# A change to a kernel

A Trainium2 kernel in Tile for eight cores. Each change is traced through the code before it is run; then its result is given, and at the end why.

## The inputs

From the reference program:

~~~python
kernel_name = 'mk_adj_resnorm_d2_adj_256_554312'
~~~

The reference program's inputs, by name, type and shape, before any split over the cores:

~~~text
x: bfloat16 [128, 128, 256]
adj: bfloat16 [128, 128, 128]
L0_gnn_W_t: bfloat16 [256, 256]
L0_gnn_b_t: bfloat16 [256]
L0_gnn_W_h: bfloat16 [256, 256]
L0_gnn_theta: bfloat16 [256, 256]
L1_gnn_w_se: bfloat16 [3, 256]
L1_gnn_b_se: bfloat16 [3]
L1_gnn_conv1_w: bfloat16 [256, 256, 1]
L1_gnn_bn1_g: bfloat16 [256]
L1_gnn_bn1_b: bfloat16 [256]
L1_gnn_bn1_m: bfloat16 [256]
L1_gnn_bn1_v: bfloat16 [256]
L1_gnn_conv2_w: bfloat16 [256, 256, 17]
L1_gnn_bn2_g: bfloat16 [256]
L1_gnn_bn2_b: bfloat16 [256]
L1_gnn_bn2_m: bfloat16 [256]
L1_gnn_bn2_v: bfloat16 [256]
L1_gnn_w_msg: bfloat16 [256, 256]
L1_gnn_b_msg: bfloat16 [256]
L1_gnn_w_ih: bfloat16 [768, 512]
L1_gnn_b_ih: bfloat16 [768]
L1_gnn_w_hh: bfloat16 [768, 256]
L1_gnn_b_hh: bfloat16 [768]
~~~

## The kernel

This version passes the check below.

~~~python
from types import SimpleNamespace
import concourse.bass as bass
from concourse import mybir
from concourse.libnrt import PhysicalAddress, logical_to_physical_core_id
from concourse.masks import make_identity
from concourse.replica_groups import get_dma_mask_from_physical
BF = mybir.dt.bfloat16
F32 = mybir.dt.float32
ACT = mybir.ActivationFunctionType
ALU = mybir.AluOpType
AX = mybir.AxisListType
PSB = {"A": 3, "X": 1, "Y": 1, "Z": 1, "B": 2}
G = 4
NG = 4
DEL = 0.25
EPS = 1e-5
def input_shard_spec():
    ax = ("core_a", "core_b", "hbm")
    return {
        "x": (ax, None, None), "adj": (ax, None, None),
        "L1_gnn_conv2_w": (None, "hbm", None),
        "L1_gnn_w_ih": (ax, None), "L1_gnn_w_hh": (ax, None),
    }
def kernel(tc, ins, outs):
    nc = tc.nc
    V, S, P, T, SY = nc.vector, nc.scalar, nc.gpsimd, nc.tensor, nc.sync
    out = outs[0][:, :, :]
    I = {k: v[tuple(slice(None) for _ in v.shape)] for k, v in ins.items()}
    with (
        tc.sbuf_pool(name="const", bufs=1) as cp,
        tc.sbuf_pool(name="work", bufs=2) as wp,
        tc.sbuf_pool(name="small", bufs=3) as sp,
        tc.psum_pool(name="ps", bufs=1) as pp,
    ):
        def psf(name="pf", tag="A"):
            return pp.tile([128, 512], F32, tag=tag, name=name, bufs=PSB[tag])
        def psb(name="pb", tag="A"):
            return pp.tile([128, 1024], BF, tag=tag, name=name, bufs=PSB[tag])
        nat = tc.sbuf_pool(name="nat", bufs=1)
        np_ = nat.__enter__()
        RW = cp.tile([128, 8, 1088], BF, name="RW")
        SW = cp.tile([128, 8, 1280], BF, name="SW")
        W16 = cp.tile([128, 2, 256], BF, name="W16")
        GWr = np_.tile([128, 8, 576], BF, name="GWr")
        GW = cp.tile([128, 6, 768], BF, name="GW")
        land = [nc.dram_tensor(f"land{g}", [7, 128, G * 256], BF)[:, :, :] for g in range(NG - 1)]
        lands = [cp.tile([128, 7, 2, 256], BF, name=f"lands{h}") for h in range(2)]
        spid = S.partition_id()
        vpid = V.partition_id()
        xg, ag = [], []
        for g in range(NG):
            xg.append(cp.tile([128, G, 256], BF, name=f"x{g}"))
            ag.append(cp.tile([128, G, 128], BF, name=f"adj{g}"))
        def load_group(g, q=SY):
            q.dma_start(out=xg[g][:], in_=I["x"][g * G:(g + 1) * G].rearrange("b n d -> n b d"))
            q.dma_start(out=ag[g][:], in_=I["adj"][g * G:(g + 1) * G].rearrange("b n m -> n b m"))
        w2n = np_.tile([128, 2, 128 * 17], BF, name="w2n")
        thWh = cp.tile([128, 2, 512], BF, name="thWh")
        Wt = cp.tile([128, 2, 256], BF, name="Wt")
        gwn = np_.tile([96, 768], BF, name="gwn")
        w1n = np_.tile([128, 2, 256], BF, name="w1n")
        wmn = np_.tile([128, 2, 256], BF, name="wmn")
        wsn = np_.tile([128, 256], BF, name="wsn")
        btr = cp.tile([128, 256], BF, name="btr")
        ones0 = cp.tile([128, 128], BF, name="ones0")
        onec = cp.tile([128, 1], BF, name="onec")
        negdel = cp.tile([128, 1], BF, name="negdel")
        halfneg = cp.tile([128, 16], F32, name="halfneg")
        ident = cp.tile([128, 128], BF, name="ident")
        bse = cp.tile([3, 1], BF, name="bse")
        vec = {}
        def loadvec(q, nm, n):
            t = cp.tile([128, n], BF, name="v_" + nm)
            q.dma_start(out=t[:], in_=I["L1_gnn_" + nm].rearrange("(j p) -> p j", p=128))
            vec[nm] = t
        V.memset(btr[:], 0.0)
        V.memset(onec[:], 1.0)
        V.memset(ones0[:], 0.0)
        V.memset(ones0[0:1, :], 1.0)
        V.memset(negdel[:], -DEL)
        posdel = cp.tile([128, 1], F32, name="posdel")
        V.memset(posdel[:], DEL)
        V.memset(wsn[:], 0.0)
        V.memset(halfneg[:], -0.5)
        make_identity(nc, ident[:])
        SY.dma_start(out=xg[0][:], in_=I["x"][0:G].rearrange("b n d -> n b d"))
        S.dma_start(out=ag[0][:], in_=I["adj"][0:G].rearrange("b n m -> n b m"))
        SY.dma_start(out=thWh[:, :, 0:256], in_=I["L0_gnn_theta"].rearrange("(k p) e -> p k e", p=128))
        S.dma_start(out=thWh[:, :, 256:512], in_=I["L0_gnn_W_h"].rearrange("(k p) e -> p k e", p=128))
        SY.dma_start(out=wmn[:], in_=I["L1_gnn_w_msg"].rearrange("(j p) c -> p j c", p=128))
        for nm in ("bn1_v", "bn1_g", "bn1_m", "bn1_b"):
            loadvec(P, nm, 2)
        loadvec(P, "b_hh", 6)
        loadvec(SY, "b_msg", 2)
        SY.dma_start(out=Wt[:], in_=I["L0_gnn_W_t"].rearrange("(k p) e -> p k e", p=128))
        SY.dma_start(out=w2n[:, 0], in_=I["L1_gnn_conv2_w"][0:128].rearrange("o c t -> o (c t)"))
        SY.dma_start(out=btr[0:1, :], in_=I["L0_gnn_b_t"].unsqueeze(0))
        SY.dma_start(out=wsn[0:3, :], in_=I["L1_gnn_w_se"])
        SY.dma_start(out=bse[:], in_=I["L1_gnn_b_se"].unsqueeze(1))
        SY.dma_start(out=w2n[:, 1], in_=I["L1_gnn_conv2_w"][128:256].rearrange("o c t -> o (c t)"))
        load_group(1)
        SY.dma_start(out=w1n[:], in_=I["L1_gnn_conv1_w"].rearrange("(j p) c t -> p j (c t)", p=128))
        SY.dma_start(out=gwn[:, 0:512], in_=I["L1_gnn_w_ih"][:, :])
        SY.dma_start(out=gwn[:, 512:768], in_=I["L1_gnn_w_hh"][:, :])
        for nm in ("bn2_v", "bn2_g", "bn2_m", "bn2_b"):
            loadvec(SY, nm, 2)
        loadvec(SY, "b_ih", 6)
        def rsqrt(dst, src, n):
            P.tensor_tensor(out=dst, in0=src, in1=halfneg[:, 0:n], op=ALU.pow)
        cc_ctx = tc.collective(replica_groups=[list(range(8))], shared_outs=[RW[:], SW[:], GWr[:], lands[0][:], lands[1][:]] + land, sems=4 + NG)
        cc = cc_ctx.__enter__()
        SL = "R p f -> S p R f"
        phs, Ut, UT1, UT2 = [], [], [], []
        for i in range(2):
            t = cp.tile([128, 2, G, 4, 38], BF, name=f"ph{i}")
            V.memset(t[:].rearrange("p k b f n -> p (k b f) n")[:, :, 0:2], 0.0)
            V.memset(t[:].rearrange("p k b f n -> p (k b f) n")[:, :, 34:38], 0.0)
            phs.append(t)
            t = cp.tile([128, G, 128], BF, name=f"Ut{i}")
            V.memset(t[:], 0.0)
            V.memset(t[:, :, 5:7], 1.0)
            V.memset(t[:, :, 35:37], 1.0)
            Ut.append(t)
            t = cp.tile([128, 512], BF, name=f"UT1{i}")
            V.memset(t[:], 0.0)
            UT1.append(t)
            t = cp.tile([128, 512], BF, name=f"UT2{i}")
            V.memset(t[:], 0.0)
            UT2.append(t)
        K = tc.keep_in_program_order
        w2r = np_.tile([128, 2, 5, 128], BF, name="w2r")
        why = "the index is below 8, so its half is below 4"
        vtap = nc.s_assert_within(vpid >> 1, 0, 3, skip_runtime_bounds_check_because=why) * 4
        scol = nc.s_assert_within(spid >> 1, 0, 3, skip_runtime_bounds_check_because=why) * 64
        def pick_taps(ob):
            wv = w2n[:].rearrange("p k (c t) -> p k t c", t=17)
            V.tensor_copy(out=w2r[:, ob, 0:4], in_=wv[:, ob, bass.ds(vtap, 4)])
            V.tensor_copy(out=w2r[:, ob, 4], in_=wv[:, ob, 16])
        def share_raw():
            rw = np_.tile([128, 1088], BF, name="rw")
            pt, p16 = psb("w2p"), psb("w16")
            for ob in range(2):
                for t in range(4):
                    T.transpose(pt[:, t * 256 + ob * 128:t * 256 + (ob + 1) * 128], w2r[:, ob, t], ident[:])
                T.transpose(p16[:, ob * 128:(ob + 1) * 128], w2r[:, ob, 4], ident[:])
            S.copy(out=rw[:, 0:1024], in_=pt[:])
            S.copy(out=rw[:, 1024:1088], in_=p16[:, bass.ds(scol, 64)])
            return cc.remote_dma_broadcast_einops(RW[:], rw[:], remote_sem=cc.sems[0], repeat=SL)
        def share_sums():
            sw = np_.tile([128, 1280], BF, name="sw")
            for i, qs in enumerate((((0, 2), (1, 3)), ((0, 1), (2, 3)), ((0, 1, 2, 3),))):
                pq = psf("sums", "XYZ"[i])
                for q, taps in enumerate(qs):
                    for ob in range(2):
                        for t in taps:
                            T.matmul(pq[:, q * 256 + ob * 128:q * 256 + (ob + 1) * 128], lhsT=w2r[:, ob, t], rhs=ident[:], start=t == taps[0], stop=t == taps[-1])
                n = len(qs) * 256
                S.copy(out=sw[:, i * 512:i * 512 + n], in_=pq[:, 0:n])
            cc.remote_dma_broadcast_einops(SW[:], sw[:], remote_sem=cc.sems[1], repeat=SL)
        def share_gru():
            pt = psb("gwp", "B")
            for k in range(6):
                K(T.transpose(pt[:, k * 96:(k + 1) * 96], gwn[:, k * 128:(k + 1) * 128], ident[0:96, 0:96]))
            gw = np_.tile([128, 576], BF, name="gw")
            K(S.copy(out=gw[:], in_=pt[:, 0:576]))
            cc.remote_dma_broadcast_einops(GWr[:], gw[:], remote_sem=cc.sems[2], repeat=SL)
        def share_wait(inc):
            cc.wait_inc(cc.sems[0], inc, acquire=[RW[:]], expected_ns=6500)
            cc.wait_inc(cc.sems[1], inc, acquire=[SW[:]], expected_ns=7000)
            cc.wait_inc(cc.sems[2], inc, acquire=[GWr[:]], expected_ns=7000)
        def merge_tap16():
            K(S.copy(out=W16[:].rearrange("p k (v o) -> p k v o", v=4),
                   in_=RW[:, :, 1024:1088].rearrange("p (v k) o -> p k v o", k=2)))
        def merge_weights():
            for k in range(6):
                K(P.tensor_copy(out=GW[:, k].rearrange("p (r o) -> p r o", r=8), in_=GWr[:, :, k * 96:(k + 1) * 96]))
        def rawW(t, kb, ob):
            if t == 16:
                return W16[:, kb, ob * 128:(ob + 1) * 128]
            o = (t % 4) * 256 + ob * 128
            return RW[:, (t // 4) * 2 + kb, o:o + 128]
        def sumW(q, v, kb, ob):
            if v == 4:
                return rawW(16, kb, ob)
            return SW[:, 2 * v + kb, q * 256 + ob * 128:q * 256 + (ob + 1) * 128]
        def gruW(k, j):
            return GW[:, k, j * 128:(j + 1) * 128]
        sc, bb = {}, {}
        b1 = cp.tile([128, 2], F32, name="b1")
        b2 = cp.tile([128, 2], F32, name="b2")
        w1T = cp.tile([128, 2, 256], BF, name="w1T")
        wmT = cp.tile([128, 2, 256], BF, name="wmT")
        wsT = cp.tile([128, 2, 128], BF, name="wsT")
        def bn_consts(k):
            ve = cp.tile([128, 2], F32, name="ve" + k)
            K(P.tensor_scalar(out=ve[:], in0=vec[f"bn{k}_v"][:], scalar1=EPS, scalar2=None, op0=ALU.add))
            rs = cp.tile([128, 2], F32, name="rs" + k)
            rsqrt(rs[:], ve[:], 2)
            sc[k] = cp.tile([128, 2], F32, name="sc" + k)
            P.tensor_tensor(out=sc[k][:], in0=rs[:], in1=vec[f"bn{k}_g"][:], op=ALU.mult)
            t1 = cp.tile([128, 2], F32, name="t1" + k)
            P.tensor_tensor(out=t1[:], in0=sc[k][:], in1=vec[f"bn{k}_m"][:], op=ALU.mult)
            bb[k] = cp.tile([128, 2], F32, name="bb" + k)
            P.tensor_tensor(out=bb[k][:], in0=vec[f"bn{k}_b"][:], in1=t1[:], op=ALU.subtract)
        def fold_biases():
            def fold_bias(w, bias_ap, n, e):
                npart = w.shape[0]
                sm = sp.tile([npart, n], F32, tag="fsm", name="fsm")
                be = sp.tile([npart, n], F32, tag="fbe", name="fbe")
                be2 = sp.tile([npart, n], F32, tag="fbe2", name="fbe2")
                e.tensor_reduce(out=sm[:], in_=w, axis=AX.X, op=ALU.add)
                e.tensor_scalar(out=be[:], in0=sm[:], scalar1=-DEL, scalar2=None, op0=ALU.mult)
                e.tensor_tensor(out=be2[:], in0=be[:], in1=bias_ap, op=ALU.add)
                for q in range(n):
                    e.tensor_scalar(out=be[:, q:q + 1], in0=be2[:, q:q + 1], scalar1=1.0 / (256 * DEL), scalar2=None, op0=ALU.mult)
                    e.tensor_scalar(out=w[:, q], in0=w[:, q], scalar1=be[:, q:q + 1], scalar2=None, op0=ALU.add)
            return (lambda: fold_bias(wmn[:], vec["b_msg"][:], 2, V)), (lambda: fold_bias(wsn[0:3].unsqueeze(1), bse[:], 1, V))
        def transposes(srcs, dst_flat, tag="B"):
            pt = psb("wtp", tag)
            for q, s_ in enumerate(srcs):
                T.transpose(pt[:, q * 128:(q + 1) * 128], s_, ident[:])
            S.copy(out=dst_flat, in_=pt[:, 0:len(srcs) * 128])
        def conv1_weights():
            transposes([w1n[:, ob, kb * 128:(kb + 1) * 128] for kb in range(2) for ob in range(2)],
                       w1T[:].rearrange("p k o -> p (k o)"))
            pw = psf("w1s", "Z")
            for ob in range(2):
                for kb in range(2):
                    T.matmul(pw[:, ob:ob + 1], lhsT=w1T[:, kb, ob * 128:(ob + 1) * 128], rhs=negdel[:], start=kb == 0, stop=kb == 1)
            return pw
        def conv1_bias(pw):
            V.tensor_tensor(out=b1[:], in0=pw[:, 0:2], in1=sc["1"][:], op=ALU.mult)
            V.tensor_tensor(out=b1[:], in0=b1[:], in1=bb["1"][:], op=ALU.add)
        def conv2_bias():
            bn_consts("2")
            P.tensor_scalar(out=b2[:], in0=bb["2"][:], scalar1=DEL, scalar2=None, op0=ALU.subtract)
        def msg_weights():
            transposes([wmn[:, ob, kb * 128:(kb + 1) * 128] for kb in range(2) for ob in range(2)],
                       wmT[:].rearrange("p k o -> p (k o)"))
            transposes([wsn[:, kb * 128:(kb + 1) * 128] for kb in range(2)], wsT[:].rearrange("p k o -> p (k o)"))
        brz = cp.tile([128, 4], F32, name="brz")
        bhn = cp.tile([128, 2], F32, name="bhn")
        hbhn = cp.tile([128, 2], F32, name="hbhn")
        bin_ = cp.tile([128, 2], F32, name="bin")
        def gru_bias():
            pw = psf("hhs", "B")
            for j in range(6):
                for kb in range(2):
                    T.matmul(pw[:, j:j + 1], lhsT=gruW(4 + kb, j), rhs=negdel[:], start=kb == 0, stop=kb == 1)
            bs_ = sp.tile([128, 6], F32, tag="bsum", name="bsum")
            V.tensor_tensor(out=bs_[:], in0=pw[:, 0:6], in1=vec["b_hh"][:], op=ALU.add)
            V.tensor_copy(out=bhn[:], in_=bs_[:, 4:6])
            V.tensor_scalar(out=hbhn[:], in0=bs_[:, 4:6], scalar1=0.5, scalar2=None, op0=ALU.mult)
            K(V.tensor_copy(out=bin_[:], in_=vec["b_ih"][:, 4:6]))
            V.tensor_tensor(out=brz[:], in0=bs_[:, 0:4], in1=vec["b_ih"][:, 0:4], op=ALU.add)
            V.tensor_scalar(out=brz[:], in0=brz[:], scalar1=0.5, scalar2=None, op0=ALU.mult)
        def norm_coeffs(mv, eps):
            rs = sp.tile([128, G], F32, tag="rs", name="rs")
            ve = sp.tile([128, G], F32, tag="ve", name="ve")
            V.tensor_scalar(out=ve[:], in0=mv[:, :, 1], scalar1=eps, scalar2=None, op0=ALU.add)
            rsqrt(rs[:], ve[:], G)
            nb = sp.tile([128, G], F32, tag="nb", name="nb")
            V.scalar_tensor_tensor(out=nb[:], in0=mv[:, :, 0], scalar=-1.0, in1=rs[:], op0=ALU.mult, op1=ALU.mult)
            return rs, nb
        def stageL0(g):
            start = g < 2
            x, a = xg[g], ag[g]
            fl = lambda t: t[:].rearrange("p b d -> p (b d)")
            xT = wp.tile([128, 2, 512], BF, tag="xT", name="xT")
            aT = wp.tile([128, 512], BF, tag="aT", name="aT", bufs=4)
            dege = sp.tile([128, G], F32, tag="dege", name="dege")
            nrm = sp.tile([128, G], F32, tag="nrm", name="nrm")
            fs = wp.tile([128, G, 256], BF, tag="fs", name="fs")
            het = wp.tile([128, G, 256], BF, tag="het", name="het")
            tg = wp.tile([128, G, 256], BF, tag="tg", name="tg")
            gate = wp.tile([128, G, 256], BF, tag="gate", name="gate")
            s1 = wp.tile([128, G, 256], BF, tag="s1", name="s1")
            h2 = lambda t, h: t[:, 2 * h:2 * h + 2].rearrange("p b d -> p (b d)")
            m = SimpleNamespace(x=x, aT=aT, het=het, gate=gate, s1=s1)
            def turn_x():
                pt = psb("xTp", "B")
                for kb in range(2):
                    for b in range(G):
                        T.transpose(pt[:, kb * 512 + b * 128:kb * 512 + (b + 1) * 128], x[:, b, kb * 128:(kb + 1) * 128], ident[:])
                S.copy(out=xT[:].rearrange("p k n -> p (k n)"), in_=pt[:])
            def turn_a():
                pt = psb("aTp", "B")
                for b in range(G):
                    T.transpose(pt[:, b * 128:(b + 1) * 128], a[:, b], ident[:])
                S.copy(out=aT[:], in_=pt[:, 0:512])
            def degrees():
                if start:
                    deg = sp.tile([128, G], F32, tag="degs", name="degs")
                    V.tensor_reduce(out=deg[:], in_=a[:], axis=AX.X, op=ALU.add)
                    src = deg[:]
                else:
                    pdeg = psf("deg", "B")
                    for b in range(G):
                        T.matmul(pdeg[:, b:b + 1], lhsT=aT[:, b * 128:(b + 1) * 128], rhs=onec[:], start=True, stop=True)
                    src = pdeg[:, 0:G]
                V.tensor_scalar(out=dege[:], in0=src, scalar1=1e-6, scalar2=None, op0=ALU.add)
            def norms():
                rsqrt(nrm[:], dege[:], G)
            def theta_wh(b, het_on_v=False):
                pf = psf("fh")
                for kb in range(2):
                    T.matmul(pf[:], lhsT=xT[:, kb, b * 128:(b + 1) * 128], rhs=thWh[:, kb], start=kb == 0, stop=kb == 1)
                S.activation(out=fs[:, b], in_=pf[:, 0:256], func=ACT.Copy, scale=nrm[:, b:b + 1])
                if het_on_v:
                    V.tensor_copy(out=het[:, b], in_=pf[:, 256:512])
                else:
                    S.copy(out=het[:, b], in_=pf[:, 256:512])
            def gates(h):
                pg = psf("gate", "XY"[h] if start else "A")
                for q in range(2):
                    b = 2 * h + q
                    dst = pg[:, q * 256:(q + 1) * 256]
                    for kb in range(2):
                        T.matmul(dst, lhsT=xT[:, kb, b * 128:(b + 1) * 128], rhs=Wt[:, kb], start=kb == 0, stop=False)
                    T.matmul(dst, lhsT=ones0[:], rhs=btr[:], start=False, stop=True)
                S.activation(out=h2(tg, h), in_=pg[:], func=ACT.Tanh, scale=0.5)
            def gate_half(h):
                V.tensor_scalar(out=h2(gate, h), in0=h2(tg, h), scalar1=0.5, scalar2=0.5, op0=ALU.mult, op1=ALU.add)
            def fhom(h):
                ph = psf("fhom", "Z" if start and h == 0 else "A")
                for q in range(2):
                    b = 2 * h + q
                    T.matmul(ph[:, q * 256:(q + 1) * 256], lhsT=aT[:, b * 128:(b + 1) * 128], rhs=fs[:, b], start=True, stop=True)
                return ph
            def mix(h, ph, qs=(0, 1)):
                for q in qs:
                    b = 2 * h + q
                    V.scalar_tensor_tensor(out=s1[:, b], in0=ph[:, q * 256:(q + 1) * 256], scalar=nrm[:, b:b + 1], in1=het[:, b], op0=ALU.mult, op1=ALU.subtract)
            def front():
                turn_x()
                turn_a()
                degrees()
                norms()
                for b in range(G):
                    theta_wh(b)
                gates(0)
                gates(1)
                V.tensor_scalar(out=fl(gate), in0=fl(tg), scalar1=0.5, scalar2=0.5, op0=ALU.mult, op1=ALU.add)
                for h in range(2):
                    mix(h, fhom(h))
            m.turn_x, m.turn_a, m.degrees, m.norms, m.theta_wh, m.gates, m.gate_half = turn_x, turn_a, degrees, norms, theta_wh, gates, gate_half
            m.fhom, m.mix, m.front = fhom, mix, front
            return m
        def stageL0b(g, m):
            x, aT, het, gate, s1 = m.x, m.aT, m.het, m.gate, m.s1
            h2 = lambda t, h: t[:, 2 * h:2 * h + 2].rearrange("p b d -> p (b d)")
            u1 = wp.tile([128, G, 256], BF, tag="tg", name="u1")
            o = wp.tile([128, G, 256], BF, tag="o", name="o")
            om = wp.tile([128, G, 256], BF, tag="gate", name="om")
            ee = wp.tile([128, G, 256], BF, tag="het", name="ee")
            rl = wp.tile([128, G, 256], BF, tag="s1", name="rl")
            qq = wp.tile([128, G, 256], BF, tag="tg", name="qq")
            yy = wp.tile([128, G, 256], BF, tag="fs", name="yy")
            x1 = wp.tile([128, G, 256], BF, tag="x1", name="x1")
            mv = sp.tile([128, G, 2], F32, tag="mv", name="mv")
            rs = sp.tile([128, G], F32, tag="rs", name="rs")
            x1T = wp.tile([128, 2, 512], BF, tag="x1T", name="x1T", bufs=4)
            n = SimpleNamespace()
            def elu_a(h):
                V.tensor_tensor(out=h2(u1, h), in0=h2(gate, h), in1=h2(s1, h), op=ALU.mult)
            def elu_b(h):
                V.tensor_tensor(out=h2(o, h), in0=h2(u1, h), in1=h2(het, h), op=ALU.add)
            def elu_c(h):
                V.tensor_scalar(out=h2(om, h), in0=h2(o, h), scalar1=0.0, scalar2=None, op0=ALU.min)
                S.activation(out=h2(ee, h), in_=h2(om, h), func=ACT.Exp)
                V.tensor_scalar(out=h2(rl, h), in0=h2(o, h), scalar1=0.0, scalar2=None, op0=ALU.max)
            def elu(h):
                elu_a(h)
                elu_b(h)
                elu_c(h)
            def residual(h, eng=P):
                eng.tensor_tensor(out=h2(qq, h), in0=h2(rl, h), in1=h2(x, h), op=ALU.add)
            def stats(h):
                V.tensor_tensor(out=h2(yy, h), in0=h2(ee, h), in1=h2(qq, h), op=ALU.add)
                sts = [sp.tile([128, 6], F32, tag="st", name="st") for _ in range(2)]
                for q in range(2):
                    V.bn_stats(out=sts[q][:], in_=yy[:, 2 * h + q])
                for q in range(2):
                    V.bn_aggr(out=mv[:, 2 * h + q], in_=sts[q][:])
                ve = sp.tile([128, 2], F32, tag="ve", name="ve")
                V.tensor_scalar(out=ve[:], in0=mv[:, 2 * h:2 * h + 2, 1], scalar1=EPS, scalar2=None, op0=ALU.add)
                return ve
            def rstd(h, ve):
                rsqrt(rs[:, 2 * h:2 * h + 2], ve[:], 2)
            def apply(h):
                for q in range(2):
                    b = 2 * h + q
                    V.tensor_scalar(out=x1[:, b], in0=yy[:, b], scalar1=mv[:, b, 0:1], scalar2=rs[:, b:b + 1], op0=ALU.subtract, op1=ALU.mult)
            pt = []
            def turn(h):
                if not pt:
                    pt.append(psb("x1Tp", "B" if g < 2 else "A"))
                for kb in range(2):
                    for b in (2 * h, 2 * h + 1):
                        T.transpose(pt[0][:, kb * 512 + b * 128:kb * 512 + (b + 1) * 128], x1[:, b, kb * 128:(kb + 1) * 128], ident[:])
            def out_half(h):
                S.activation(out=x1T[:, :, h * 256:(h + 1) * 256], in_=pt[0][:].rearrange("p (k n) -> p k n", k=2)[:, :, h * 256:(h + 1) * 256],
                             func=ACT.Identity, bias=posdel[:])
            def back():
                for h in range(2):
                    elu(h)
                    residual(h)
                    rstd(h, stats(h))
                    apply(h)
                for h in range(2):
                    turn(h)
                S.activation(out=x1T[:].rearrange("p k n -> p (k n)"), in_=pt[0][:], func=ACT.Identity, bias=posdel[:])
                return x1T, aT
            n.elu_a, n.elu_b, n.elu_c = elu_a, elu_b, elu_c
            n.elu, n.residual, n.stats, n.rstd, n.apply, n.turn, n.out_half, n.back, n.res = elu, residual, stats, rstd, apply, turn, out_half, back, (x1T, aT)
            return n
        def stageL1(g, x1T, aT):
            ph = phs[g % 2]
            pv = ph[:].rearrange("p k b f n -> p (k b) f n")
            U = Ut[g % 2]
            U1, U2 = UT1[g % 2], UT2[g % 2]
            LV = wp.tile([128, 8, 8, 36], BF, tag="LV", name="LV")
            Ae = wp.tile([128, 512], BF, tag="Ae", name="Ae")
            A = wp.tile([128, 512], BF, tag="A", name="A")
            msg = wp.tile([128, G, 256], BF, tag="msg", name="msg")
            xnT = wp.tile([128, 2, 512], BF, tag="xnT", name="xnT", bufs=3)
            D1 = wp.tile([128, 8, 38], BF, tag="D1", name="D1")
            D3 = wp.tile([128, 8, 38], BF, tag="D3", name="D3")
            m = SimpleNamespace(res=(ph, LV, x1T, xnT))
            def conv1():
                for ob in range(2):
                    pc = psf("c1")
                    for kb in range(2):
                        T.matmul(pc[:], lhsT=w1T[:, kb, ob * 128:(ob + 1) * 128], rhs=x1T[:, kb], start=kb == 0, stop=kb == 1)
                    S.activation(out=ph[:, ob, :, :, 2:34].rearrange("p b f k -> p b k f"), in_=pc[:].rearrange("p (b k f) -> p b k f", b=G, f=4),
                                 func=ACT.Relu, bias=b1[:, ob:ob + 1], scale=sc["1"][:, ob:ob + 1])
            def sequences():
                q_ = lambda f, s_=0, n=36: pv[:, :, f, s_:s_ + n]
                sub = lambda o_, a_, b_, e=V: e.tensor_tensor(out=o_, in0=a_, in1=b_, op=ALU.subtract)
                sub(LV[:, 6], q_(0, 1), q_(3), P)
                sub(LV[:, 1], q_(2), q_(3))
                sub(D1[:], q_(0, 0, 38), q_(1, 0, 38))
                sub(D3[:], q_(2, 0, 38), q_(1, 0, 38), P)
                sub(LV[:, 3], q_(1), q_(3))
                sub(LV[:, 4], q_(1, 1), q_(3))
                sub(LV[:, 0], D1[:, :, 0:36], LV[:, 1])
                sub(LV[:, 2], D1[:, :, 1:37], LV[:, 1])
                sub(LV[:, 5], D3[:, :, 0:36], LV[:, 6])
                sub(LV[:, 7], D3[:, :, 1:37], LV[:, 6])
            def coords():
                ps_ = psf("s")
                for b in range(G):
                    for kb in range(2):
                        T.matmul(ps_[:, b * 4:b * 4 + 3], lhsT=x1T[:, kb, b * 128:(b + 1) * 128], rhs=wsT[:, kb, 0:3], start=kb == 0, stop=kb == 1)
                V.tensor_copy(out=U[:, :, 0:3], in_=ps_[:, 0:16].rearrange("p (b k) -> p b k", k=4)[:, :, 0:3])
                P.tensor_scalar(out=U[:, :, 32:35], in0=U[:, :, 0:3], scalar1=2.0, scalar2=None, op0=ALU.mult)
                sq3 = sp.tile([128, G, 3], F32, tag="sq3", name="sq3")
                P.tensor_tensor(out=sq3[:], in0=U[:, :, 0:3], in1=U[:, :, 0:3], op=ALU.mult)
                nsq = sp.tile([128, G], F32, tag="nsq", name="nsq")
                V.tensor_reduce(out=nsq[:], in_=sq3[:], axis=AX.X, op=ALU.add, negate=True)
                P.tensor_copy(out=U[:, :, 3:4], in_=nsq[:].unsqueeze(2))
                P.tensor_tensor(out=U[:, :, 4:5], in0=nsq[:].unsqueeze(2), in1=U[:, :, 3:4], op=ALU.subtract)
                P.tensor_copy(out=U[:, :, 37:39], in_=U[:, :, 3:5])
            def turn_u():
                pt = psb("Up")
                for b in range(G):
                    T.transpose(pt[:, b * 128:(b + 1) * 128], U[:, b], ident[:])
                S.copy(out=U1[0:7, :], in_=pt[0:7, 0:512])
                S.copy(out=U2[0:7, :], in_=pt[32:39, 0:512])
            def dist():
                pd = psf("dist")
                for b in range(G):
                    bs = slice(b * 128, (b + 1) * 128)
                    T.matmul(pd[:, bs], lhsT=U1[:, bs], rhs=U2[:, bs], start=True, stop=True)
                S.activation(out=Ae[:], in_=pd[:], func=ACT.Exp)
                V.tensor_tensor(out=A[:], in0=Ae[:], in1=aT[:], op=ALU.mult)
            def messages():
                for h in range(2):
                    pm = psf("msg")
                    for q in range(2):
                        b = 2 * h + q
                        for kb in range(2):
                            T.matmul(pm[:, q * 256:(q + 1) * 256], lhsT=x1T[:, kb, b * 128:(b + 1) * 128], rhs=wmT[:, kb], start=kb == 0, stop=kb == 1)
                    S.activation(out=msg[:, 2 * h:2 * h + 2].rearrange("p b d -> p (b d)"), in_=pm[:], func=ACT.Relu)
            def gather():
                for ob in range(2):
                    pn = psf("nmp")
                    for b in range(G):
                        bs = slice(b * 128, (b + 1) * 128)
                        T.matmul(pn[:, bs], lhsT=msg[:, b, ob * 128:(ob + 1) * 128], rhs=A[:, bs], start=True, stop=True)
                    S.copy(out=xnT[:, ob], in_=pn[:])
            def all_():
                conv1()
                sequences()
                coords()
                turn_u()
                dist()
                messages()
                gather()
                return m.res
            m.conv1, m.sequences, m.coords, m.turn_u, m.dist, m.messages, m.gather, m.all = conv1, sequences, coords, turn_u, dist, messages, gather, all_
            return m
        def stageB(g, ph, LV, x1T, xnT):
            pv = ph[:].rearrange("p k b f n -> p (k b) f n")
            seq = {q: LV[:, q] for q in range(8)}
            seq[8] = pv[:, :, 3, 0:36]
            raw = lambda j, n: [(lambda kb, ob, t=4 * v + j: rawW(t, kb, ob)) for v in range(n)]
            sm = lambda q, n: [(lambda kb, ob, v=v: sumW(q, v, kb, ob)) for v in range(n)]
            def product(dst, taps, s_, ob):
                n = 2 * len(taps)
                i = 0
                for v, w in enumerate(taps):
                    for kb in range(2):
                        T.matmul(dst.rearrange("p (b r) -> p b r", b=G), lhsT=w(kb, ob), rhs=seq[s_][:, kb * G:(kb + 1) * G, v:v + 32],
                                 start=i == 0, stop=i == n - 1)
                        i += 1
            xcT = wb.tile([128, 2, 512], BF, tag="xcT", name="xcT")
            for ob in range(2):
                s2, bo = sc["2"][:, ob:ob + 1], b2[:, ob:ob + 1]
                X, Y, Z = psf("X", "X"), psf("Y", "Y"), psf("Z", "Z")
                qs = lambda t, q: t[:, q * 128:(q + 1) * 128]
                if g == 0:
                    product(qs(X, 0), raw(0, 5), 0, ob)
                    product(qs(X, 1), raw(1, 4), 5, ob)
                    product(qs(X, 2), raw(2, 4), 2, ob)
                    product(qs(X, 3), raw(3, 4), 7, ob)
                product(qs(Z, 0), sm(4, 5), 8, ob)
                product(qs(Y, 0), sm(0, 5), 1, ob)
                product(qs(Y, 1), sm(1, 4), 6, ob)
                product(qs(Y, 2), sm(2, 5), 3, ob)
                product(qs(Y, 3), sm(3, 4), 4, ob)
                Zs = wb.tile([128, 128], F32, tag="Zs", name="Zs")
                S.activation(out=Zs[:], in_=Z[:, 0:128], func=ACT.Identity, scale=s2, bias=bo)
                M = wb.tile([128, 2, 128], BF, tag="M", name="M")
                S.activation(out=M[:].rearrange("p c n -> p (c n)"), in_=Y[:, 256:512], func=ACT.Copy, scale=s2)
                Gs = wb.tile([128, 2, 128], BF, tag="Gs", name="Gs")
                V.scalar_tensor_tensor(out=Gs[:], in0=Y[:, 0:256].rearrange("p (a n) -> p a n", a=2), scalar=s2,
                                       in1=Zs[:].unsqueeze(1).broadcast_to([128, 2, 128]), op0=ALU.mult, op1=ALU.add)
                H = wb.tile([128, 2, 2, 128], BF, tag="H", name="H")
                V.tensor_tensor(out=H[:], in0=Gs[:].unsqueeze(1).broadcast_to([128, 2, 2, 128]),
                                in1=M[:].unsqueeze(2).broadcast_to([128, 2, 2, 128]), op=ALU.add)
                H2 = wb.tile([128, 4, G, 32], BF, tag="H2", name="H2")
                (P if g < NG - 1 else V).tensor_tensor(out=H2[:], in0=H[:].rearrange("p c a (b r) -> p (c a) b r", b=G),
                                in1=x1T[:, ob].rearrange("p (b r f) -> p f b r", b=G, f=4), op=ALU.add)
                if g:
                    product(qs(X, 0), raw(0, 5), 0, ob)
                    product(qs(X, 1), raw(1, 4), 5, ob)
                    product(qs(X, 2), raw(2, 4), 2, ob)
                    product(qs(X, 3), raw(3, 4), 7, ob)
                Rr = wb.tile([128, 512], BF, tag="Rr", name="Rr")
                V.scalar_tensor_tensor(out=Rr[:], in0=X[:], scalar=s2, in1=H2[:].rearrange("p f b r -> p (f b r)"), op0=ALU.mult, op1=ALU.add)
                S.activation(out=xcT[:, ob].rearrange("p (b r f) -> p f b r", b=G, f=4), in_=Rr[:].rearrange("p (f b r) -> p f b r", f=4, b=G), func=ACT.Relu)
            if g == NG - 1:
                last_gru(g, x1T, xnT, xcT)
                return
            trz = wb.tile([128, 4, 512], BF, tag="trz", name="trz", bufs=1)
            kxs = [(2, xnT, 0), (3, xnT, 1), (4, x1T, 0), (5, x1T, 1), (0, xcT, 0), (1, xcT, 1)]
            for ob in range(4):
                pr = psf("rz", "B")
                for i, (k, m, mk) in enumerate(kxs):
                    T.matmul(pr[:], lhsT=gruW(k, ob), rhs=m[:, mk], start=i == 0, stop=i == 5)
                S.activation(out=trz[:, ob], in_=pr[:], func=ACT.Tanh, scale=0.5, bias=brz[:, ob:ob + 1])
            rz = wb.tile([128, 4, 512], BF, tag="rzg", name="rzg")
            for q in range(2):
                V.tensor_scalar(out=rz[:, 2 * q:2 * q + 2], in0=trz[:, 2 * q:2 * q + 2], scalar1=0.5 - 0.25 * q, scalar2=0.5 + 0.25 * q, op0=ALU.mult, op1=ALU.add)
            y2 = wb.tile([128, 2, 512], BF, tag="y2", name="y2")
            for ob in range(2):
                pgh = psf("ghn", "B")
                for kb in range(2):
                    T.matmul(pgh[:], lhsT=gruW(4 + kb, 4 + ob), rhs=x1T[:, kb], start=kb == 0, stop=kb == 1)
                pgi = psf("gin", "B")
                ki = [(2, xnT, 0), (3, xnT, 1), (0, xcT, 0), (1, xcT, 1)]
                for i, (k, m, mk) in enumerate(ki):
                    T.matmul(pgi[:], lhsT=gruW(k, 4 + ob), rhs=m[:, mk], start=i == 0, stop=i == 3)
                u = wb.tile([128, 512], BF, tag="gu", name="gu")
                V.scalar_tensor_tensor(out=u[:], in0=pgh[:], scalar=bhn[:, ob:ob + 1], in1=rz[:, ob], op0=ALU.add, op1=ALU.mult)
                v = wb.tile([128, 512], BF, tag="gv", name="gv")
                V.tensor_tensor(out=v[:], in0=pgi[:], in1=u[:], op=ALU.add)
                n_ = wb.tile([128, 512], BF, tag="gn", name="gn")
                S.activation(out=n_[:], in_=v[:], func=ACT.Tanh, bias=bin_[:, ob:ob + 1])
                nD = wb.tile([128, 512], BF, tag="gu", name="nD")
                V.tensor_scalar(out=nD[:], in0=n_[:], scalar1=DEL, scalar2=None, op0=ALU.add)
                d_ = wb.tile([128, 512], BF, tag="gd", name="gd")
                V.tensor_tensor(out=d_[:], in0=x1T[:, ob], in1=nD[:], op=ALU.subtract)
                p_ = wb.tile([128, 512], BF, tag="gv", name="gp")
                P.tensor_tensor(out=p_[:], in0=rz[:, 2 + ob], in1=d_[:], op=ALU.mult)
                V.tensor_tensor(out=y2[:, ob], in0=p_[:], in1=nD[:], op=ALU.add)
            py = psb("yT", "B")
            for b in range(G):
                for kb in range(2):
                    T.transpose(py[:, b * 256 + kb * 128:b * 256 + (kb + 1) * 128], y2[:, kb, b * 128:(b + 1) * 128], ident[:])
            mv = sp.tile([128, G, 2], F32, tag="mv", name="mv")
            for b in range(G):
                st = sp.tile([128, 6], F32, tag="st", name="st")
                V.bn_stats(out=st[:], in_=py[:, b * 256:(b + 1) * 256])
                V.bn_aggr(out=mv[:, b], in_=st[:])
            rs, nb = norm_coeffs(mv, 0.25 * EPS)
            ot = wb.tile([128, G * 256], BF, tag="ot", name="ot")
            for b in range(G):
                S.activation(out=ot[:, b * 256:(b + 1) * 256], in_=py[:, b * 256:(b + 1) * 256], func=ACT.Identity, scale=rs[:, b:b + 1], bias=nb[:, b:b + 1])
            ov = out.rearrange("(r g b) n d -> g r n b d", r=8, g=NG)[g]
            to_rank0(ot[:], [land[g][r] for r in range(7)], land[g], cc.sems[3 + g], [
                (ov[0], ot[:].rearrange("n (b d) -> n b d", b=G))] + [
                (ov[1:8, :, b], land[g][:, :, b * 256:(b + 1) * 256]) for b in range(G)])
        def to_rank0(src, slots, land_ap, sem, stores):
            eng = mybir.EngineType
            for arm in tc.SwitchCoreId([eng.Pool, eng.SP]):
                r = arm.logical % 8
                first = arm.logical - r
                phys = [logical_to_physical_core_id(first + i, arm.node_id_4, trn_type="TRN2") for i in range(8)]
                masks = [get_dma_mask_from_physical(p, phys[0]) for p in phys]
                if r:
                    pa = PhysicalAddress.from_phys(phys[0], node_id=arm.node_id_4)
                    cc.remote_dma(slots[r - 1], src, remote_sem=sem, pid=pa.pnc, routing_id=pa.rid, dma_engine_mask=masks[r])
                else:
                    SY.dma_start(out=stores[0][0], in_=stores[0][1])
                    cc.wait_inc(sem, sum(bin(m).count("1") for m in masks[1:]), acquire=[land_ap])
                    for dst, from_ in stores[1:]:
                        SY.dma_start(out=dst, in_=from_)
        def last_gru(g, x1T, xnT, xcT):
            kxs = [(4, x1T, 0), (5, x1T, 1), (2, xnT, 0), (3, xnT, 1), (0, xcT, 0), (1, xcT, 1)]
            kgi = [(2, xnT, 0), (3, xnT, 1), (0, xcT, 0), (1, xcT, 1)]
            kgh = [(4, x1T, 0), (5, x1T, 1)]
            tags = (dict(R="A", Z="A", GH="B", GI="B"), dict(R="A", Z="X", GH="Z", GI="B"))
            obs = lambda ob: slice(ob * 256, (ob + 1) * 256)
            x1m = wb.tile([128, 2, 512], BF, tag="trz", name="x1m", bufs=1)
            V.tensor_scalar(out=x1m[:], in0=x1T[:], scalar1=DEL, scalar2=None, op0=ALU.subtract)
            for h in range(2):
                hs = slice(h * 256, (h + 1) * 256)
                def acc(tag, j0, ks):
                    p = psf("g" + tag, tags[h][tag])
                    for ob in range(2):
                        for i, (k, m, mk) in enumerate(ks):
                            T.matmul(p[:, obs(ob)], lhsT=gruW(k, j0 + ob), rhs=m[:, mk, hs], start=i == 0, stop=i == len(ks) - 1)
                    return p
                pgh = acc("GH", 4, kgh)
                pr = acc("R", 0, kxs)
                pgi = acc("GI", 4, kgi)
                pz = acc("Z", 2, kxs)
                t_ = wb.tile([128, 2, 512], BF, tag="rzg", name="lt")
                rz = wb.tile([128, 512], BF, tag="Rr", name="lrz")
                ghb = wb.tile([128, 512], BF, tag="H", name="lgh")
                n_ = wb.tile([128, 512], BF, tag="gn", name="ln")
                u = wb.tile([128, 512], BF, tag="gu", name="lu")
                v = wb.tile([128, 512], BF, tag="gv", name="lv")
                d_ = wb.tile([128, 2, 256], BF, tag="gd", name="ld")
                p_ = wb.tile([128, 512], BF, tag="gv", name="lp")
                y2 = wb.tile([128, 2, 256], BF, tag="y2", name="ly")
                for ob in range(2):
                    S.activation(out=ghb[:, obs(ob)], in_=pgh[:, obs(ob)], func=ACT.Identity, scale=0.5, bias=hbhn[:, ob:ob + 1])
                for ob in range(2):
                    S.activation(out=t_[:, 0, obs(ob)], in_=pr[:, obs(ob)], func=ACT.Tanh, scale=0.5, bias=brz[:, ob:ob + 1])
                V.scalar_tensor_tensor(out=u[:], in0=t_[:, 0], scalar=1.0, in1=ghb[:], op0=ALU.add, op1=ALU.mult)
                V.tensor_tensor(out=v[:], in0=pgi[:], in1=u[:], op=ALU.add)
                for ob in range(2):
                    S.activation(out=n_[:, obs(ob)], in_=v[:, obs(ob)], func=ACT.Tanh, bias=bin_[:, ob:ob + 1])
                for ob in range(2):
                    S.activation(out=t_[:, 1, obs(ob)], in_=pz[:, obs(ob)], func=ACT.Tanh, scale=0.5, bias=brz[:, 2 + ob:3 + ob])
                V.tensor_scalar(out=rz[:], in0=t_[:, 1], scalar1=0.25, scalar2=0.75, op0=ALU.mult, op1=ALU.add)
                V.tensor_tensor(out=d_[:], in0=x1m[:, :, hs], in1=n_[:].rearrange("p (k n) -> p k n", k=2), op=ALU.subtract)
                V.tensor_tensor(out=p_[:], in0=rz[:], in1=d_[:].rearrange("p k n -> p (k n)"), op=ALU.mult)
                V.tensor_tensor(out=y2[:].rearrange("p k n -> p (k n)"), in0=p_[:], in1=n_[:], op=ALU.add)
                py = psb("lyT", "Y")
                mv = sp.tile([128, 2, 2], F32, tag="lmv", name="lmv")
                for b in range(2):
                    for kb in range(2):
                        T.transpose(py[:, b * 256 + kb * 128:b * 256 + (kb + 1) * 128], y2[:, kb, b * 128:(b + 1) * 128], ident[:])
                    st = sp.tile([128, 6], F32, tag="st", name="st")
                    V.bn_stats(out=st[:], in_=py[:, b * 256:(b + 1) * 256])
                    V.bn_aggr(out=mv[:, b], in_=st[:])
                ve = sp.tile([128, 2], F32, tag="lve", name="lve")
                V.tensor_scalar(out=ve[:], in0=mv[:, :, 1], scalar1=0.25 * EPS, scalar2=None, op0=ALU.add)
                rs = sp.tile([128, 2], F32, tag="lrs", name="lrs")
                rsqrt(rs[:], ve[:], 2)
                ot = wb.tile([128, 2, 256], BF, tag="lot", name="lot")
                for b in range(2):
                    V.tensor_scalar(out=ot[:, b], in0=py[:, b * 256:(b + 1) * 256], scalar1=mv[:, b, 0:1], scalar2=rs[:, b:b + 1], op0=ALU.subtract, op1=ALU.mult)
                ov = out.rearrange("(r g h b) n d -> g h b n r d", r=8, g=NG, h=2)[g, h]
                to_rank0(ot[:].rearrange("p b d -> p (b d)"), [lands[h][:, r].rearrange("p b d -> p (b d)") for r in range(7)],
                         lands[h][:], cc.sems[2 + NG + h],
                         [(ov[:, :, 0].rearrange("b n d -> n b d"), ot[:])] + [(ov[b][:, 1:8], lands[h][:, :, b]) for b in range(2)])
        b = {}
        et = mybir.EngineType
        with tc.manual_schedule(engines={et.PE, et.Activation, et.DVE, et.Pool}):
            warm = cp.tile([128, 512], BF, name="warm")
            V.memset(warm[:], 0.0)
            pw = psf("warm", "Z")
            for _ in range(6):
                T.matmul(pw[:], lhsT=warm[:, 0:128], rhs=warm[:], start=True, stop=True)
            f0, f1 = stageL0(0), stageL0(1)
            fold_msg, fold_se = fold_biases()
            f0.turn_x()
            f0.degrees()
            f0.norms()
            bn_consts("1")
            f0.turn_a()
            fold_msg()
            f0.theta_wh(0, True)
            f0.theta_wh(1, True)
            pick_taps(0)
            f0.theta_wh(2, True)
            f0.theta_wh(3, True)
            f0.gates(0)
            f0.gates(1)
            p0 = f0.fhom(0)
            p1 = f0.fhom(1)
            k0 = stageL0b(0, f0)
            f0.gate_half(0)
            f0.mix(0, p0)
            pick_taps(1)
            inc = share_raw()
            f1.turn_x()
            k0.elu_a(0)
            f0.gate_half(1)
            k0.elu_b(0)
            f0.mix(1, p1, (0,))
            k0.elu_c(0)
            k0.residual(0)
            f0.mix(1, p1, (1,))
            share_sums()
            f1.degrees()
            f1.norms()
            k0.elu_a(1)
            fold_se()
            k0.elu_b(1)
            k0.elu_c(1)
            f1.turn_a()
            v0 = k0.stats(0)
            k0.rstd(0, v0)
            k0.residual(1, V)
            pw = conv1_weights()
            msg_weights()
            v1 = k0.stats(1)
            k0.rstd(1, v1)
            conv2_bias()
            f1.theta_wh(0)
            f1.theta_wh(1)
            k0.apply(0)
            k0.turn(0)
            k0.out_half(0)
            conv1_bias(pw)
            k0.apply(1)
            k0.turn(1)
            k0.out_half(1)
            l0 = stageL1(0, *k0.res)
            l0.conv1()
            l0.coords()
            l0.sequences()
            f1.theta_wh(2)
            f1.theta_wh(3)
            f1.gates(0)
            f1.gates(1)
            load_group(2, S)
            share_gru()
            share_wait(inc)
            l0.turn_u()
            q0 = f1.fhom(0)
            q1 = f1.fhom(1)
            f1.gate_half(0)
            f1.mix(0, q0)
            l0.dist()
            l0.messages()
            k1 = stageL0b(1, f1)
            k1.elu_a(0)
            f1.gate_half(1)
            k1.elu_b(0)
            f1.mix(1, q1)
            k1.elu_c(0)
            k1.residual(0)
            merge_tap16()
            l0.gather()
            b[0] = l0.res
            k1.elu_a(1)
            k1.elu_b(1)
            k1.elu_c(1)
            k1.residual(1)
            load_group(3, S)
            v0 = k1.stats(0)
            k1.rstd(0, v0)
            v1 = k1.stats(1)
            k1.rstd(1, v1)
            k1.apply(0)
            k1.turn(0)
            k1.out_half(0)
            k1.apply(1)
            k1.turn(1)
            k1.out_half(1)
        a = {1: k1.res}
        merge_weights()
        gru_bias()
        a[2] = stageL0(2)
        a[2].front()
        nat.__exit__(None, None, None)
        wbp = tc.sbuf_pool(name="workb", bufs=2)
        wb = wbp.__enter__()
        for g in range(NG):
            if g + 1 < NG:
                b[g + 1] = stageL1(g + 1, *a.pop(g + 1)).all()
            if g + 3 < NG:
                a[g + 3] = stageL0(g + 3)
                a[g + 3].front()
            if g + 2 < NG:
                a[g + 2] = stageL0b(g + 2, a[g + 2]).back()
            stageB(g, *b.pop(g))
        cc_ctx.__exit__(None, None, None)
        wbp.__exit__(None, None, None)
~~~

## The check

Each version is built for the chip and then run in the instruction-level simulator with its race detector on. The run must end, and the outputs must be finite and agree with the reference within bounds. A version can fail by a data race, a semaphore race, a deadlock, NaN or inf, wrong values, a read of memory that it has not written, or a refusal by the build. The simulator fills memory that was never written with NaN and refuses most reads of bytes that still belong to an earlier tile. Tile gives a tile its slot at its first write; tiles of one tag take their slots in the order in which the code first writes them, while other ready work may be reordered; a deadlock over slots is found when the kernel is built.

## Change 1, to the kernel above

~~~diff
--- before.py
+++ after.py
@@ -67,17 +67,25 @@
         negdel = cp.tile([128, 1], BF, name="negdel")
         halfneg = cp.tile([128, 16], F32, name="halfneg")
         ident = cp.tile([128, 128], BF, name="ident")
-        bse = cp.tile([3, 1], BF, name="bse")
         vec = {}
         def loadvec(q, nm, n):
             t = cp.tile([128, n], BF, name="v_" + nm)
             q.dma_start(out=t[:], in_=I["L1_gnn_" + nm].rearrange("(j p) -> p j", p=128))
             vec[nm] = t
+        warm = cp.tile([128, 512], BF, name="warm")
+        V.memset(warm[:], 0.0)
         V.memset(btr[:], 0.0)
         V.memset(onec[:], 1.0)
         V.memset(ones0[:], 0.0)
         V.memset(ones0[0:1, :], 1.0)
         V.memset(negdel[:], -DEL)
+        bsr = cp.tile([128, 3], BF, name="bsr")
+        V.memset(bsr[:], 0.0)
+        mean = cp.tile([128, 128], BF, name="mean")
+        V.memset(mean[:], -1.0 / 256)
+        unit = cp.tile([128, 128], BF, name="unit")
+        V.memset(unit[:], 0.0)
+        V.memset(unit[0:1, :], 1.0 / (256 * DEL))
         posdel = cp.tile([128, 1], F32, name="posdel")
         V.memset(posdel[:], DEL)
         V.memset(wsn[:], 0.0)
@@ -96,7 +104,7 @@
         SY.dma_start(out=w2n[:, 0], in_=I["L1_gnn_conv2_w"][0:128].rearrange("o c t -> o (c t)"))
         SY.dma_start(out=btr[0:1, :], in_=I["L0_gnn_b_t"].unsqueeze(0))
         SY.dma_start(out=wsn[0:3, :], in_=I["L1_gnn_w_se"])
-        SY.dma_start(out=bse[:], in_=I["L1_gnn_b_se"].unsqueeze(1))
+        SY.dma_start(out=bsr[0:1, :], in_=I["L1_gnn_b_se"].unsqueeze(0))
         SY.dma_start(out=w2n[:, 1], in_=I["L1_gnn_conv2_w"][128:256].rearrange("o c t -> o (c t)"))
         load_group(1)
         SY.dma_start(out=w1n[:], in_=I["L1_gnn_conv1_w"].rearrange("(j p) c t -> p j (c t)", p=128))
@@ -173,7 +181,7 @@
                    in_=RW[:, :, 1024:1088].rearrange("p (v k) o -> p k v o", k=2)))
         def merge_weights():
             for k in range(6):
-                K(P.tensor_copy(out=GW[:, k].rearrange("p (r o) -> p r o", r=8), in_=GWr[:, :, k * 96:(k + 1) * 96]))
+                K(V.tensor_copy(out=GW[:, k].rearrange("p (r o) -> p r o", r=8), in_=GWr[:, :, k * 96:(k + 1) * 96]))
         def rawW(t, kb, ob):
             if t == 16:
                 return W16[:, kb, ob * 128:(ob + 1) * 128]
@@ -214,7 +222,7 @@
                 for q in range(n):
                     e.tensor_scalar(out=be[:, q:q + 1], in0=be2[:, q:q + 1], scalar1=1.0 / (256 * DEL), scalar2=None, op0=ALU.mult)
                     e.tensor_scalar(out=w[:, q], in0=w[:, q], scalar1=be[:, q:q + 1], scalar2=None, op0=ALU.add)
-            return (lambda: fold_bias(wmn[:], vec["b_msg"][:], 2, V)), (lambda: fold_bias(wsn[0:3].unsqueeze(1), bse[:], 1, V))
+            return lambda: fold_bias(wmn[:], vec["b_msg"][:], 2, V)
         def transposes(srcs, dst_flat, tag="B"):
             pt = psb("wtp", tag)
             for q, s_ in enumerate(srcs):
@@ -238,6 +246,11 @@
             transposes([wmn[:, ob, kb * 128:(kb + 1) * 128] for kb in range(2) for ob in range(2)],
                        wmT[:].rearrange("p k o -> p (k o)"))
             transposes([wsn[:, kb * 128:(kb + 1) * 128] for kb in range(2)], wsT[:].rearrange("p k o -> p (k o)"))
+            pf = psf("fse", "Z")
+            for kb in range(2):
+                T.matmul(pf[:, 0:3], lhsT=mean[:], rhs=wsT[:, kb, 0:3], start=kb == 0, stop=False)
+            T.matmul(pf[:, 0:3], lhsT=unit[:], rhs=bsr[:], start=False, stop=True)
+            V.tensor_tensor(out=wsT[:, :, 0:3], in0=wsT[:, :, 0:3], in1=pf[:, 0:3].unsqueeze(1).broadcast_to([128, 2, 3]), op=ALU.add)
         brz = cp.tile([128, 4], F32, name="brz")
         bhn = cp.tile([128, 2], F32, name="bhn")
         hbhn = cp.tile([128, 2], F32, name="hbhn")
@@ -289,7 +302,7 @@
                     T.transpose(pt[:, b * 128:(b + 1) * 128], a[:, b], ident[:])
                 S.copy(out=aT[:], in_=pt[:, 0:512])
             def degrees():
-                if start:
+                if g == 0:
                     deg = sp.tile([128, G], F32, tag="degs", name="degs")
                     V.tensor_reduce(out=deg[:], in_=a[:], axis=AX.X, op=ALU.add)
                     src = deg[:]
@@ -682,13 +695,11 @@
         b = {}
         et = mybir.EngineType
         with tc.manual_schedule(engines={et.PE, et.Activation, et.DVE, et.Pool}):
-            warm = cp.tile([128, 512], BF, name="warm")
-            V.memset(warm[:], 0.0)
             pw = psf("warm", "Z")
             for _ in range(6):
                 T.matmul(pw[:], lhsT=warm[:, 0:128], rhs=warm[:], start=True, stop=True)
             f0, f1 = stageL0(0), stageL0(1)
-            fold_msg, fold_se = fold_biases()
+            fold_msg = fold_biases()
             f0.turn_x()
             f0.degrees()
             f0.norms()
@@ -717,14 +728,13 @@
             k0.elu_c(0)
             k0.residual(0)
             f0.mix(1, p1, (1,))
+            k0.elu_a(1)
+            f1.turn_a()
             share_sums()
+            k0.elu_b(1)
+            k0.elu_c(1)
             f1.degrees()
             f1.norms()
-            k0.elu_a(1)
-            fold_se()
-            k0.elu_b(1)
-            k0.elu_c(1)
-            f1.turn_a()
             v0 = k0.stats(0)
             k0.rstd(0, v0)
             k0.residual(1, V)
@@ -742,24 +752,24 @@
             k0.apply(1)
             k0.turn(1)
             k0.out_half(1)
+            load_group(2, S)
             l0 = stageL1(0, *k0.res)
             l0.conv1()
             l0.coords()
+            f1.theta_wh(2)
             l0.sequences()
-            f1.theta_wh(2)
             f1.theta_wh(3)
+            l0.turn_u()
             f1.gates(0)
+            l0.dist()
             f1.gates(1)
-            load_group(2, S)
             share_gru()
             share_wait(inc)
-            l0.turn_u()
+            l0.messages()
+            f1.gate_half(0)
             q0 = f1.fhom(0)
+            f1.mix(0, q0)
             q1 = f1.fhom(1)
-            f1.gate_half(0)
-            f1.mix(0, q0)
-            l0.dist()
-            l0.messages()
             k1 = stageL0b(1, f1)
             k1.elu_a(0)
             f1.gate_half(1)
@@ -785,11 +795,11 @@
             k1.apply(1)
             k1.turn(1)
             k1.out_half(1)
+            merge_weights()
         a = {1: k1.res}
-        merge_weights()
-        gru_bias()
         a[2] = stageL0(2)
         a[2].front()
+        gru_bias()
         nat.__exit__(None, None, None)
         wbp = tc.sbuf_pool(name="workb", bufs=2)
         wb = wbp.__enter__()
~~~

### Trace

1. The diff in order.
 - Constants: `bse` goes. `warm` and its memset move up. New are `bsr` [128,3], `mean` [128,128] and `unit` [128,128], all BF in `cp`.
 - Load: the `b_se` DMA now lands in `bsr[0:1, :]`.
 - `merge_weights`: six copies move from `P` to `V`.
 - `fold_biases`: returns one lambda; `fold_se` disappears.
 - `msg_weights`: gains `pf = psf("fse", "Z")`, three matmuls and a `V` add into `wsT[:, :, 0:3]`.
 - `degrees`: the reduce path serves only g = 0; g = 1 uses the PSUM path, tag "B".
 - Schedule: `f1.turn_a`, `share_sums`, `k0.elu_*`, `f1.degrees`, `f1.norms`, `load_group(2, S)`, `f1.theta_wh(2)`, `l0.turn_u`, `l0.dist`, `l0.messages`, `f1.gate_half`, `f1.fhom`, `f1.mix`, `merge_weights` and `gru_bias` move.

2. Constants. Who writes each byte before it is read? `bsr` is zeroed whole, then row 0 is loaded, and Tile orders the two writes by their overlap. `unit` is zeroed, then row 0 is set to 1/(256·DEL) = 1/64. `mean` is set whole to -1/256, and `warm` is filled before the warm matmuls. Growth per partition is 6 + 256 + 256 bytes against a removed 2, which is small. All bytes are written.

3. The algebra of the fold. Previously `w` gained `(-DEL*sum + b)/(256*DEL)`, which is -sum/256 + b/64. Now `mean` as `lhsT` gives, on every output partition, -1/256 times the sum over the 128 contraction rows of `wsT[:, kb, 0:3]`; kb = 0 and 1 cover all 256 inputs. `unit` adds `b/64` from row 0. The three matmuls form one group with `start` on the first and `stop` on the last, which matches the accumulation rule in the Trainium skill's PSUM page: the first matmul clears the written bits and later ones add. The value agrees with the old one apart from rounding.

4. Operands of the new add. `in0` is SBUF [128,2,3], `in1` is PSUM broadcast to [128,2,3], and `out` is SBUF. One tensor input comes from PSUM, and VectorE may read PSUM, so the form is legal. Its output equals `in0` exactly, so each element is read at its own address.

5. The tag of `pf`. `PSB["Z"]` is 1, so "Z" has one slot. Its users inside the manual schedule, in code order, are `warm`, `f0.fhom(0)`, the third sum of `share_sums`, `w1s` of `conv1_weights`, `fse`, then `f1.fhom(0)`. The first handovers:
 - `warm` has no reader beyond its own matmuls.
 - `fhom` for h = 0 is read by `f0.mix(0, p0)`, which precedes `share_sums` in code order.
 - The third sum is read by an `S.copy` inside `share_sums`, before `conv1_weights`.
 These close.

6. The handover from `w1s` to `fse`. The code order is:
 `pw = conv1_weights()`
 `msg_weights()`
 `v1 = k0.stats(1)` … `k0.apply(0)`, `k0.turn(0)`, `k0.out_half(0)`
 `conv1_bias(pw)`.
 `w1s` is written by four matmuls on columns 0 and 1. Its only reader is `V.tensor_tensor(out=b1[:], in0=pw[:, 0:2], ...)` in `conv1_bias`. The slot therefore frees only after that `V` instruction.

7. Can that reader run before `fse` needs the slot? The first write of `fse` is the kb = 0 matmul in `msg_weights`, which must wait for the slot. The `V` add in `msg_weights` reads `pf[:, 0:3]`, so it waits for the `fse` matmuls. In `V` order that add stands before `k0.stats(1)` and `conv1_bias(pw)`. All of this is inside `tc.manual_schedule(engines={et.PE, et.Activation, et.DVE, et.Pool})`, which lists DVE and PE, so these streams are taken in written order. The cycle is: `fse` matmul waits for `conv1_bias` on `V`; `conv1_bias` stands behind the `wsT` add on `V`; the `wsT` add waits for the `fse` matmul.

8. Does anything break the cycle? A second "Z" slot would, but `psf` passes `bufs=PSB[tag]`, which is 1. Reordering on `V` would, since `conv1_bias` needs only `pw`, `sc["1"]` and `bb["1"]`, all available without `fse`; but the manual schedule fixes DVE order. The Trainium skill's PSUM page also states the VectorE queue is strict FIFO, so once issued in this order nothing overtakes. Before the change `msg_weights` used only tag "B" tiles evacuated at once by `S.copy`, and the next "Z" tile was `f1.fhom(0)`, after `conv1_bias`. The cycle is thus new.

9. `degrees` for g = 1. `pdeg` reads `aT` and `onec`. `f1.turn_a()` now stands before `f1.degrees()`, and its `S.copy` fills `aT`. The "B" slots are two; `turn_a`'s tile is copied out in place and `pdeg` is read by the following `V` instruction. This order closes.

10. The l0 moves. `l0.turn_u` follows `l0.coords`, which writes `U`; `l0.dist` follows `turn_u`, and `l0.messages` reads `wmT` and `x1T`, both written earlier. These use tag "A" with each tile read by its own stage. `q0` and `q1` take "Z" and "A"; `f1.mix(0, q0)` directly follows the first, and `f1.mix(1, q1)` still follows the second with no "A" demand that exhausts three slots between them.

11. `merge_weights` on `V` stands after `share_wait(inc)`, whose wait acquires `GWr`. It writes `GW` before `gru_bias()` reads it. `gru_bias` still precedes the `last_gru` and `stageB` reads of `brz` and `bhn`. `load_group(2, S)` moves earlier but writes its own `xg[2]` and `ag[2]`, read only by later stages.

12. Weighing. The arithmetic, operands and the other moves hold. The slot cycle in steps 6 to 8 does not depend on timing: `fse` requests the single "Z" slot while `w1s` is still owed a read that stands behind the consumer of `fse` on the same engine. The forecast is a deadlock over slots, expected to be found when the kernel is built.

Verdict before the run: it deadlocks (chance of passing: 4 in 100).

### Result

The version deadlocked.

~~~text
concourse.bass_interp.DeadlockException: Deadlock detected!
Tile fse_480 (needed by I-481, InstMatmult from kernel.py::251) is waiting for a slot of tag 'Z' of pool 'ps' (bufs=1); all of that tag's slots are held by w1s_465.
If the tiles on a line above must be live at the same time, raise bufs= for their tag or give some of them another tag.
Core 0, ins I-482, InstMatmult from kernel.py::251 deadlocked waiting for instruction I-481, InstMatmult from kernel.py::251 to start in instruction I-482
Core 0, ins I-483, InstMatmult from kernel.py::252 deadlocked waiting for instruction I-482, InstMatmult from kernel.py::251 to start in instruction I-483
Core 0, ins I-484, InstTensorTensor from kernel.py::253 deadlocked waiting for instruction I-483, InstMatmult from kernel.py::252 to complete in instruction I-484
Core 0, ins I-484, InstTensorTensor from kernel.py::253 deadlocked waiting for instruction I-481, InstMatmult from kernel.py::251 to complete in instruction I-484
Core 0, ins I-484, InstTensorTensor from kernel.py::253 deadlocked waiting for instruction I-482, InstMatmult from kernel.py::251 to complete in instruction I-484
Core 0, ins I-485, InstTensorTensor from kernel.py::392 deadlocked waiting for instruction I-484, InstTensorTensor from kernel.py::253 to start in instruction I-485
Core 0, ins I-488, InstBNStats from kernel.py::395 deadlocked waiting for instruction I-485, InstTensorTensor from kernel.py::392 to complete in instruction I-488
Core 0, ins I-489, InstBNStats from kernel.py::395 deadlocked waiting for instruction I-485, InstTensorTensor from kernel.py::392 to complete in instruction I-489
Core 0, ins I-489, InstBNStats from kernel.py::395 deadlocked waiting for instruction I-488, InstBNStats from kernel.py::395 to start in instruction I-489
Core 0, ins I-490, InstBNStatsAggregate from kernel.py::397 deadlocked waiting for instruction I-488, Ins
~~~

## Trying a fix

Steps 6 to 8 found it: fse_480 waits at I-481 for the one "Z" slot held by w1s_465, whose reader stands on V behind I-484. The message is cut at the end. fse needs a slot without an owed reader; "X" was emptied by share_sums, and PSUM has no ninth bank.

~~~diff
--- before.py
+++ after.py
@@ -247,5 +247,5 @@
                        wmT[:].rearrange("p k o -> p (k o)"))
             transposes([wsn[:, kb * 128:(kb + 1) * 128] for kb in range(2)], wsT[:].rearrange("p k o -> p (k o)"))
-            pf = psf("fse", "Z")
+            pf = psf("fse", "X")
             for kb in range(2):
                 T.matmul(pf[:, 0:3], lhsT=mean[:], rhs=wsT[:, kb, 0:3], start=kb == 0, stop=False)
~~~

The first sum of share_sums leaves "X" by its S.copy, before conv1_weights. The V add then frees fse before f1.gates(0) takes "X", while w1s keeps "Z" until conv1_bias. PSUM stays at eight slots. The moved stages and the PSUM degrees of g = 1 were hidden behind the deadlock; their "A" and "B" tiles all have readers that can run in order. SBUF grows by about 0.5 KiB and should still fit, though narrowly. Chance of passing: 88 in 100.

The patched version passed the check.

The run confirms the "X" slot and the forecast: the build ends, and the moved stages and the `degrees` of g = 1 pass together; the patched version was not run on a chip. The patch cures the fault for the check and gives up no part of the change. It only makes `f1.gates(0)` wait for the `wsT` add to free "X". No other printed place needs mending, and the SBUF tiles fit.

## Why change 1 failed

The rule comes from the message and the code: a tag with one buffer gives its next tile a slot only after every access to the previous tile is done. Before the change `msg_weights` took only "B" tiles, so no new "Z" tile was asked for between `conv1_weights()` and `conv1_bias(pw)`, and the late read of `w1s` was harmless.

On a chip. The build stops while the instructions are being ordered, so no program exists and nothing reaches a chip.

The trace in hindsight. The forecast was right, and steps 6 to 8 decided it. The recounts hold: four `w1s` matmuls, three `fse` matmuls, one "Z" buffer, and the folded terms -sum/256 and b/64. The patched version settles the open places in the simulator: the tensor add with PSUM `pf`, `f1.degrees` after `f1.turn_a`, and the moved l0 stages and `merge_weights`.

To carry over. When a helper gains a tile on a tag with one buffer, find the earlier tile whose slot it must take, which is the previous tile of that tag, and locate that tile's last accesses. Where the order of the engines is fixed, check that none of these accesses waits for an instruction that needs the new tile, be it by standing behind it on the same engine or through a chain over other engines.
